# A change to a kernel

A Trainium2 kernel in raw Bass. Each change is traced through the code before it is run; then its result is given, and at the end why.

## The inputs

From the reference program:

~~~python
kernel_name = 'mk_xattn_ffn_d2_seqx_r8_369f1e'
~~~

The reference program's inputs, by name, type and shape:

~~~text
x: float32 [32, 64, 128]
ctx_1024: float32 [32, 64, 128]
mask_Bx1x1xS2_ff0: float32 [32, 1, 1, 64]
L0_xattn_w_q: float32 [128, 128]
L0_xattn_b_q: float32 [128]
L0_xattn_w_k: float32 [128, 128]
L0_xattn_b_k: float32 [128]
L0_xattn_w_v: float32 [128, 128]
L0_xattn_b_v: float32 [128]
L0_xattn_w_o: float32 [128, 128]
L0_xattn_b_o: float32 [128]
L0_ffn_shared_gate: float32 [128, 352]
L0_ffn_shared_up: float32 [128, 352]
L0_ffn_shared_down: float32 [352, 128]
L0_ffn_routed_gate: float32 [7, 128, 352]
L0_ffn_routed_up: float32 [7, 128, 352]
L0_ffn_routed_down: float32 [7, 352, 128]
L0_ffn_Wr: float32 [128, 7]
L0_ffn_routing_bias: float32 [7]
L1_xattn_tgt_bias: float32 [1, 1, 64, 64]
L1_xattn_src_wq: float32 [128, 128]
L1_xattn_src_bq: float32 [128]
L1_xattn_src_wk: float32 [128, 128]
L1_xattn_src_bk: float32 [128]
L1_xattn_src_wv: float32 [128, 128]
L1_xattn_src_bv: float32 [128]
L1_xattn_src_wo: float32 [128, 128]
L1_xattn_src_bo: float32 [128]
L1_xattn_tgt_wq: float32 [128, 128]
L1_xattn_tgt_bq: float32 [128]
L1_xattn_tgt_wk: float32 [128, 128]
L1_xattn_tgt_bk: float32 [128]
L1_xattn_tgt_wv: float32 [128, 128]
L1_xattn_tgt_bv: float32 [128]
L1_xattn_tgt_wo: float32 [128, 128]
L1_xattn_tgt_bo: float32 [128]
L1_xattn_lstm_w: float32 [384, 512]
L1_xattn_lstm_b: float32 [512]
L1_xattn_ffn_w1: float32 [128, 512]
L1_xattn_ffn_b1: float32 [512]
L1_xattn_ffn_w2: float32 [512, 128]
L1_xattn_ffn_b2: float32 [128]
L1_ffn_wg: float32 [128, 8]
L1_ffn_w1: float32 [8, 128, 512]
L1_ffn_b1: float32 [8, 512]
L1_ffn_w2: float32 [8, 512, 128]
L1_ffn_b2: float32 [8, 128]
~~~

## The kernel

This version passes the check below. Parts that the changes do not touch are left out, as marked.

~~~python
from contextlib import ExitStack
import concourse.bass as bass
import numpy as np
from concourse import mybir
F32 = mybir.dt.float32
U32 = mybir.dt.uint32
I32 = mybir.dt.int32
F32R = mybir.dt.float32r
ALU = mybir.AluOpType
ACT = mybir.ActivationFunctionType
AX = mybir.AxisListType
P = 128
D = 128
B, S = 32, 64
T = B * S
NT = T // P
H, DK = 16, 8
# ... lines 18 to 20 left out
E0, HID = 8, 352
NR = E0 - 1
CH = [(0, 128), (128, 128), (256, 96)]
QUAD = 4
NCH = E0 * HID // P
CHUNKS = [(4 * f + e, c) for f in range(E0 // QUAD) for e in range(QUAD) for c in range(3 if e < QUAD - 1 else 2)]
LAST = {e: max(a for a, (x, _) in enumerate(CHUNKS) if x == e) for e in range(E0)}
# ... lines 28 to 41 stand in the diff
NU0, NU1 = NT, 2 * NT
ROUTE_STEPS = 12
UNROLLED = 4
LAST_ROWS = 8
BIAS_COLS = 4
GROUPS = [(0, 4), (4, 8), (8, 11), (11, NT)]
ADDED_AT = [4 * hi + 7 for _, hi in GROUPS[:3]]
C_BQ, C_BK, C_BV = [0, 3, 6], [1, 4, 7], [2, 5, 8]
C_BO1, C_BO2 = 9, 10
C_LB, C_F1, C_B1 = 11, 15, 19
N_COLS = C_B1 + E1 * NF
def wait(eng, sem, value):
    if isinstance(value, int) and value <= 0:
        return
    eng.wait_ge(sem, value)
# ... lines 57 to 65 left out
def steps_of_tiles(eng, step):
    def four(g):
        for j in range(4):
            step(4 * g + j, j, 2 * g + j // 2)
    for g in range(UNROLLED):
        four(g)
# ... lines 72 to 77 stand in the diff
    with ExitStack() as ctx:
        def sb(name, shape, dt=F32):
            return ctx.enter_context(nc.sbuf_tensor(name, shape, dt))
        def psum(name, shape):
# ... lines 82 to 88 stand in the diff
        big = sb("big", [P, 4 * T])
        hT = [big[:, i * 1536:(i + 1) * 1536].rearrange("p (c t) -> p c t", c=3) for i in range(2)]
# ... lines 91 to 104 stand in the diff
        mean = sb("mean", [P, NT])
        var = sb("var", [P, NT])
        guess = sb("guess", [P, NT], I32)
        rstd = sb("rstd", [P, NT])
        nw = sb("nw", [P, NT])
        kvs = [sb(f"kvs{i}", [P, P]) for i in range(2)]
# ... lines 111 to 116 left out
        rs = [sb(f"rs{i}", [P, H]) for i in range(2)]
# ... lines 118 to 122 left out
        wu = sb("wu", [P, E0, HID])
        wd = sb("wd", [P, E0, 3, D])
# ... lines 125 to 129 left out
        cols = sb("cols", [P, N_COLS])
# ... lines 131 to 136 left out
        ident = sb("ident", [P, P])
# ... lines 138 to 141 left out
        before = small[:, 0:NR * NR]
        rev = small[:, NR * NR:NR * NR + E1]
        ebase = small[:, NR * NR + E1:]
        lg = sb("lg", [P, NT, 8])
        r1 = sb("r1", [P, NT, 8])
        r2 = sb("r2", [P, NT, 8])
        r3 = sb("r3", [P, NT, 8])
# ... lines 149 to 157 stand in the diff
        la = [sb(f"la{i}", [P, B]) for i in range(2)]
        lb = [sb(f"lb{i}", [P, B]) for i in range(2)]
        l_bias = sb("l_bias", [P, 4])
        lwo = [sb(f"lwo{u}", [P, 4 * P]) for u in range(2)]
        with ExitStack() as parts_only:
# ... lines 163 to 166 left out
            wuP = [part(f"wuP{i}", E0 * HID) for i in range(2)]
        b2r = sb("b2r", [P, E1, D])
        Hall = sb("Hall", [P, S, B])
        earlier = sb("earlier", [P, P])
        spent = wg[:, :, :].rearrange("p e k -> p (e k)")
        sums, sums_in = spent[:, 0:2 * P], spent[:, 2 * P:4 * P]
# ... lines 173 to 190 stand in the diff
            proj_done q_ready kexp_ready scores_done biased_done max_done soft_done exp_done
            mask_ready pt_done pt_copied pv_done recip_done norm_done ot_done ot_copied wo_done xo_ready resid_done
            v_copied fold_done fold_copied l_bias_ready kv_copied g_done g_copied xtm_copied bo_added b2_added x_mid_stored x_mid_loaded
# ... lines 194 to 207 stand in the diff
        def _(sp):
            sp.dma_start(X[:, :, :], io["x"].rearrange("(i p) d -> p i d", p=P)).then_inc(s["x_loaded"], 16)
            for dst, src in ((ident, "ident"), (cols, "cols"), (hm, "hm"), (small, "small"), (rows, "rows"),
                             (rb, "rb"), (sooner, "sooner"), (wr, "wr"), (wg1, "wg1"), (token, "token")):
                sp.dma_start(dst[:].rearrange("p a b -> p (a b)") if len(dst.shape) == 3 else dst[:, :],
                             io[src]).then_inc(s["consts_loaded"], 16)
            sp.dma_start(wat[:, :, :], io["wat"]).then_inc(s["attn_w_loaded"], 16)
            def ctx_tile(i, p):
                sp.dma_start(kvs[p][:, :], io["ctxT"][:, bass.ds(i * P, P)]).then_inc(kv_loaded[p], 16)
            def load0(n, p):
                wait(sp, s["proj_done"], n - 1)
                ctx_tile(n, p)
            load0(0, 0)
            sp.dma_start(lw[:, :, :], io["lw"]).then_inc(s["lstm_w_loaded"], 16)
            load0(1, 1)
            sp.dma_start(f1[:, :], io["f1"]).then_inc(s["lstm_w_loaded"], 16)
            sp.dma_start(wg[:, :, :], io["wg"]).then_inc(s["moe0_w_loaded"], 16)
            sp.dma_start(wu[:, :, :], io["wu"]).then_inc(s["moe0_w_loaded"], 16)
            for c in range(2):
                sp.dma_start(wd[:, :, c, :], io["wd"][:, c * P:c * P + P, :].rearrange("e p d -> p e d")
                             ).then_inc(s["moe0_w_loaded"], 16)
            sp.dma_start(wd[0:96, :, 2, :], io["wd"][:, 256:352, :].rearrange("e p d -> p e d")
                         ).then_inc(s["moe0_w_loaded"], 16)
            for n in range(2, NU0):
                load0(n, n % 2)
            for dst, src in ((f2[:, :, :], io["f2"].rearrange("(c p) d -> p c d", p=P)),
# ... lines 234 to 241 stand in the diff
            def expert_weights(e):
                sp.dma_start(w1s[:, bass.ds(e, 1), :].rearrange("p a f -> p (a f)"),
                             io["e1w1"][bass.ds(e * P, P), :]).then_inc(s["expert_w_loaded"], 16)
                sp.dma_start(w2s[:, bass.ds(e, 1), :, :].rearrange("p a c d -> p (a c) d"),
                             io["e1w2"][bass.ds(e * DFF, DFF), :].rearrange("(c p) d -> p c d", p=P)
                             ).then_inc(s["expert_w_loaded"], 16)
# ... lines 248 to 254 stand in the diff
            sp.wait_ge(s["acc_done"], GRP * E0 + 2)
            sp.dma_start(x_mid.rearrange("(i p) d -> p i d", p=P), X[:, :, :]).then_inc(s["x_mid_stored"], 16)
            ctx_again(4)
            expert_weights(0)
            ctx_again(5)
            sp.wait_ge(s["x_mid_stored"], 16)
            sp.wait_ge(s["ln_xn"], 3 * GRP)
            x_steps = x_mid.rearrange("(b i l) d -> l b i d", b=B, l=4)
            for l in range(4):
                sp.dma_start(X[32 * l:32 * l + 32, :, :], x_steps[l]).then_inc(s["x_mid_loaded"], 16)
            with sp.Fori(1, E1) as e:
                ctx_again(e + 5)
# ... lines 267 to 285 stand in the diff
            def link(ins):
                k[0] += 1
# ... lines 288 to 294 stand in the diff
                for h in range(2):
                    link(pool.memset(vblk[u][64 * h:64 * h + 64, :, :, h, DK:DK + 1], 1.0))
            pool.memset(c2[1][:, :], 0.0).then_inc(s["h_ready"], 1)
            pool.wait_ge(s["consts_loaded"], 16 * N_CONST)
            def scaled(ap, factor):
                link(pool.tensor_scalar(ap, ap, factor, None, ALU.mult))
# ... lines 301 to 307 left out
            pool.wait_ge(s["ln_xn"], GRP)
# ... lines 309 to 311 left out
            pool.wait_ge(s["moe0_w_loaded"], 16 * N_MOE)
# ... lines 313 to 317 left out
            def nlink(ins):
                tiny[0] += 1
                ins.then_inc(s["pool_newton"], 1)
                pool.wait_ge(s["pool_newton"], tiny[0])
# ... lines 322 to 340 left out
            def rows_of(dst, a, lo, hi):
# ... lines 342 to 345 left out
                if hi == 4:
                    last.then_inc(s["ln_xn"], 1)
# ... lines 348 to 361 left out
            def resid2(e):
                for u, (w, parts) in enumerate(((wg, wgP), (wu, wuP))):
                    resid(2 * e + u, u)
                    src, hi, lo = w[:, bass.ds(e, 1), :].rearrange("p a k -> p (a k)"), *(
                        part[:, bass.ds(e * HID, HID)] for part in parts)
                    pool.tensor_copy(hi, src).then_inc(s["w_rounded"], 1)
                    pool.wait_ge(s["w_rounded"], 2 * e + u + 1)
                    pool.tensor_tensor(lo, src, hi, ALU.subtract).then_inc(s["w_split"], 1)
# ... lines 370 to 377 left out
            pool.wait_ge(s["late_w_loaded"], 16 * N_LATE)
            pool.wait_ge(s["fold_done"], 2)
            pool.wait_ge(s["lstm_w_loaded"], 16 * N_LSTM)
# ... lines 381 to 386 left out
            def kv_copy(i):
                pool.wait_ge(s["proj_done"], NU0 + 2 * i)
                pool.tensor_copy(kvs[1][:, :], xnT[:, bass.ds(i * P, P)]).then_inc(s["kv_copied"], 1)
            def mask_copy(i, p):
                wait(pool, s["scores_done"], NU0 + 2 * i - 3 if not known(i, 0, 1) else 0)
                pool.tensor_copy(mrow[p][:, :], msk[:, bass.ds(i, 1), :].rearrange("p a s -> p (a s)")
                                 ).then_inc(s["mask_ready"], 1)
            def tile(i, p):
# ... lines 395 to 399 left out
                pool.tensor_copy(xtm.rearrange("p (t b) -> p b t", b=B)[:, bass.ds(2 * i, 2), :],
                                 xnT[:, bass.ds(i * P, P)].rearrange("p (b t) -> p b t", b=2)).then_inc(s["xtm_copied"], 1)
            mask_copy(0, 0)
            kv_copy(0)
            pool.wait_ge(s["down_done"], GRP * E0)
# ... lines 405 to 412 left out
            refine_of(12, NT)
            tile(3, 1)
            rows_of(xn_last, 12, 0, 4)
            with pool.Fori(2, NT // 2 - 3) as g:
                tile(2 * g, 0)
# ... lines 418 to 440 stand in the diff
                for _ in range(n):
                    pe.matmul(bank, warm[:, 0:P], warm[:, :], start=True, stop=True)
            pe.wait_ge(s["warm_ready"], 1)
            keep_warm(SC[:, 0, :], 18)
            pe.wait_ge(s["ln_newton"], 8)
            keep_warm(SC[:, 0, :], 8)
            pe.wait_ge(s["consts_loaded"], 16 * N_CONST)
            def rows_turned(m, bank):
                pe.wait_ge(s["ln_xn"], m + 1)
# ... lines 450 to 458 left out
            def proj(a, n, i, p):
# ... lines 460 to 469 left out
                wait(pe, s["kexp_ready"], n)
# ... lines 471 to 475 left out
            def scores(n, p, read_sem, read_count, masked=None, tile=None):
                pe.wait_ge(s["q_ready"], n + 1)
                pe.wait_ge(s["kexp_ready"], n + 1)
                wait(pe, s[read_sem], read_count)
# ... lines 480 to 491 left out
            def probs_t(n, p):
                wait(pe, s["pt_copied"], 2 * n)
# ... lines 494 to 508 left out
            def out_t(n, p):
                pe.wait_ge(s["norm_done"], n + 1)
                pe.transpose(MI[:, 0:P], on[p][:, :, :], ident[:, :]).then_inc(s["ot_done"], 1)
            for q in range(GRP):
                wait(pe, s["ln_evacuated"], q - 1)
# ... lines 514 to 516 left out
            pe.wait_ge(s["attn_w_loaded"], 16 * N_ATTN)
            pe.wait_ge(s["prep_done"], 1)
            pe.wait_ge(s["ln_evacuated"], GRP)
            def out0(n, p):
                pe.wait_ge(s["ot_copied"], n + 1)
                wait(pe, s["xo_ready"], n)
                pe.matmul(MI[:, P:2 * P], oT[p][:, :], wat[:, 0, :], start=True, stop=True).then_inc(s["wo_done"], 1)
# ... lines 524 to 627 left out
            def step1(m, v, i):
# ... lines 629 to 646 left out
                if isinstance(m, int) and 0 <= m - LAST_ROWS < 4:
                    pe.wait_ge(s["kexp_ready"], n + 3)
                    pe.wait_ge(s["ln_xn"], 3 * GRP)
# ... lines 650 to 658 left out
            pe.wait_ge(s["acc_done"], GRP * E0 + 2)
# ... lines 660 to 696 left out
            def ffn_in(i, c, bank):
                pe.matmul(bank, f1[:, c * P:c * P + P], Hall[:, 4 * i:4 * i + 4, :], start=True, stop=True
                          ).then_inc(s["f_done"], 1)
            def ffn_out(i, c, bank):
                pe.wait_ge(s["relu_done"], 4 * i + c + 1)
                last = pe.matmul(bank, F1T[i % 2][:, c, :], f2[:, c, :], start=(c == 0), stop=(c == 3))
                if c == 3:
                    last.then_inc(s["f2_done"], 1)
            def rows_t(a, lo, hi):
                pe.wait_ge(s["ln_xn"], 3 * GRP + a + 1)
# ... lines 707 to 713 stand in the diff
                for i in range(lo, hi):
                    o = 8 * (i - GROUPS[a][0])
                    last = pe.matmul(bank[:, o:o + 8], xnT[:, i * P:i * P + P], wg1[:, :], start=True, stop=True)
                if hi == GROUPS[a][1]:
                    last.then_inc(s["rows_logits"], 1)
            def lstm_step(k, kp, j, more):
# ... lines 720 to 744 left out
                for a in range(3):
                    lo, hi = GROUPS[a]
# ... lines 747 to 752 left out
                if k >= 2:
                    if j == 0:
                        wait(pe, s["f_added"], k - 2)
                    ffn_out(k - 2, j, PT[:, 0, 0:P])
                if k >= 1:
                    wait(pe, s["relu_done"], 4 * (k - 1) + j)
# ... lines 759 to 767 left out
            pe.wait_ge(s["h_ready"], S + 1)
            pe.wait_ge(s["o_done"], S - 1)
            for c in range(4):
                if c == 3:
                    pe.wait_ge(s["relu_done"], 4 * (NT - 1))
                ffn_in(NT - 1, c, SC[:, c, 0:P])
            pe.wait_ge(s["f_added"], NT - 2)
            for c in range(4):
                ffn_out(NT - 2, c, PT[:, 0, 0:P])
            for c in range(4):
                ffn_out(NT - 1, c, MI[:, 0:P])
            keep_warm(SC[:, 1, :], 12)
            rows_t(3, 11, NT)
            pe.wait_ge(s["last_evacuated"], 1)
# ... lines 782 to 788 stand in the diff
            pe.matmul(PJ[:, 0:P], sooner[:, :], hot, start=False, stop=False)
            pe.wait_ge(s["hot_copied"], 1)
            pe.matmul(MI[:, 0:2 * P], r4[:, :, :].rearrange("p i e -> p (i e)"), sums, start=True, stop=True
                      ).then_inc(s["sums_done"], 1)
            pe.wait_ge(s["sums_copied"], 1)
# ... lines 794 to 803 stand in the diff
                for c in range(NF):
                    if c % 2 == 0:
                        wait(pe, s["e1_relu_a"], 2 * e - 1 + c // 2)
                    else:
                        wait(pe, s["e1_relu_v"], 2 * e - 1 + c // 2)
                    pe.matmul(SC[:, c, 0:CAP], w1s[:, e, c * P:c * P + P], xsT[p][:, :], start=True, stop=True
                              ).then_inc(s["e1_done"], 1)
# ... lines 811 to 838 stand in the diff
                act.wait_ge(s["ln_transposed"], m + 1)
                if GRP <= m < 2 * GRP:
                    act.activation(xP[0][:, q * 512:q * 512 + 512], bank[:, :], ACT.Copy)
                act.activation(xnT[:, q * 512:q * 512 + 512], bank[:, :], ACT.Copy).then_inc(s["ln_evacuated"], 1)
            def q_copy(a, n, p):
                act.wait_ge(s["proj_done"], n + 1)
                act.activation(qT[p][:, :], PJ[:, 0:P], ACT.Identity, bias=cols[:, C_BQ[a]:C_BQ[a] + 1],
                               scale=QSCALE).then_inc(s["q_ready"], 1)
            def v_copy(n, v):
                wait(act, s["pv_done"], n - 3)
# ... lines 849 to 853 left out
            def exp(n, p):
                act.wait_ge(s["soft_done"], n + 1)
                act.activation(sc[p][:, :, :], sc[p][:, :, :], ACT.Exp).then_inc(s["exp_done"], 1)
            def pt_copy(n, p):
                for h in range(2):
                    act.wait_ge(s["pt_done"], 2 * n + 1 + h)
                    act.activation(PTs[p][:, 4 * h:4 * h + 4, :], PT[:, h, :].rearrange("p (c t) -> p c t", c=4),
                                   ACT.Copy).then_inc(s["pt_copied"], 1)
# ... lines 862 to 865 left out
            def otm_copy(n, u, i):
                act.wait_ge(s["ot_done"], n + 1)
                act.activation(otm[u].rearrange("p (t b) -> p b t", b=B)[:, bass.ds(2 * i, 2), :],
                               MI[:, 0:P].rearrange("p (b t) -> p b t", b=2), ACT.Identity,
                               bias=cols[:, C_BV[1 + u]:C_BV[1 + u] + 1]).then_inc(s["ot_copied"], 1)
            for q in range(GRP):
                rows_kept(q, TPB[q % 2])
            def xo_copy(n, p):
                act.wait_ge(s["wo_done"], n + 1)
                act.wait_ge(s["resid_done"], n + 1)
                act.activation(xo[p][:, :], MI[:, P:2 * P], ACT.Copy).then_inc(s["xo_ready"], 1)
# ... lines 877 to 903 left out
            def route_exp(a, b, count):
                act.wait_ge(s["route_step"], count)
                act.activation(r1[:, a:b, 0:NR], r1[:, a:b, 0:NR], ACT.Exp, scale=-1.0).then_inc(s["sig_ready"], 1)
            route_exp(0, 4, 2)
            for q in range(GRP):
                for a in range(NCH):
                    act.wait_ge(s["gate_done"], q * NCH + a + 1)
                    act.activation(sg[a % 2], SC[:, a % 2, :], ACT.Silu).then_inc(s["silu_done"], 1)
# ... lines 912 to 947 left out
            def g_copy(k, kp, g):
                act.wait_ge(s["g_done"], BLK * k + g + 1)
                act.activation(G[kp][:, :, g, :], SC[:, 2, 0:P].rearrange("p (t b) -> p t b", t=BLK), ACT.Identity,
                               bias=l_bias[:, g:g + 1]).then_inc(s["g_copied"], 1)
            def relu(i, c, bank):
                act.wait_ge(s["f_done"], 4 * i + c + 1)
                act.activation(F1T[i % 2][:, c, :], bank, ACT.Relu, bias=cols[:, C_F1 + c:C_F1 + c + 1]
                               ).then_inc(s["relu_done"], 1)
            def lstm_pair(g, more):
                for kp in range(2):
                    for j in range(BLK):
# ... lines 959 to 965 left out
                        else:
# ... lines 967 to 970 left out
                            act.activation(th[u][:, 3, :], [MI, PJ][u][:, 0:B], ACT.Tanh).then_inc(s["o_done"], 1)
# ... lines 972 to 974 left out
                        act.activation(tc[u][:, :], c2[u][:, :], ACT.Tanh, scale=0.5).then_inc(s["tc_done"], 1)
# ... lines 976 to 987 left out
            act.wait_ge(s["rows_transposed"], 4)
            act.activation(xnT[:, 11 * P:15 * P], PT[:, 1, :], ACT.Copy).then_inc(s["rows_evacuated"], 1)
            act.wait_ge(s["hot_turned"], 1)
            act.activation(r4[:, :, :].rearrange("p i e -> p (i e)"), PT[:, 0, 0:P], ACT.Copy).then_inc(s["hot_copied"], 1)
            act.wait_ge(s["gate_step"], 6)
            act.activation(r1[:, :, :], r1[:, :, :], ACT.Exp).then_inc(s["gexp_ready"], 1)
            def xin_copy(e, p):
# ... lines 995 to 1018 stand in the diff
            newton = [0]
            def link(ins):
                newton[0] += 1
                ins.then_inc(s["ln_newton"], 1)
                dve.wait_ge(s["ln_newton"], newton[0])
# ... lines 1024 to 1046 left out
            def stats(a, b):
                for i in range(a, b):
                    dve.bn_stats(st[:, i, :], X[:, i, :]).then_inc(s["ln_stats"], 1)
            def normalise(m):
                wait(dve, s["ln_transposed"], m - 1)
# ... lines 1052 to 1055 left out
                last.then_inc(s["ln_xn"], 1)
            def front(a, n, p):
                dve.wait_ge(s["q_ready"], n + 1)
                dve.wait_ge(s["v_copied"], n + 1)
                wait(dve, s["scores_done"], n - 1)
# ... lines 1061 to 1064 left out
            def soft(a, n, p, i):
# ... lines 1066 to 1069 left out
                if a < 2:
                    dve.tensor_reduce(mx[p][:, :].rearrange("p (r j) -> p r j", r=RG), ps, AX.X, ALU.max
                                      ).then_inc(s["max_done"], 1)
                    wait(dve, s["pt_done"], 2 * (n - 1))
                    dve.wait_ge(s["max_done"], n + 1)
                    dve.tensor_tensor(t4, ps, mx[p][:, :].rearrange("p (r j) -> p r j", r=RG).unsqueeze(3).broadcast_to(
                        [P, RG, HR, S]), ALU.subtract).then_inc(s["soft_done"], 1)
                else:
                    wait(dve, s["pt_done"], 2 * (n - 1))
# ... lines 1079 to 1081 left out
                    dve.tensor_reduce(mx[p][:, :], t, AX.X, ALU.max).then_inc(s["max_done"], 1)
# ... lines 1083 to 1085 left out
            def norm(n, p):
                dve.wait_ge(s["pv_done"], n + 1)
                o = MI[:, 0:18 * NC].rearrange("p (h d) -> p h d", h=H)
                dve.reciprocal(rs[p][:, :].unsqueeze(2), o[:, :, DK:DK + 1]).then_inc(s["recip_done"], 1)
                dve.wait_ge(s["recip_done"], n + 1)
                wait(dve, s["ot_done"], n - 1)
                dve.tensor_tensor(on[p][:, :, :], o[:, :, 0:DK], rs[p][:, :].unsqueeze(2).broadcast_to([P, H, DK]),
                                  ALU.mult).then_inc(s["norm_done"], 1)
# ... lines 1094 to 1115 left out
            dve.tensor_tensor(*(a[:, 0:512] for a in (xP[1], xnT, xP[0])), ALU.subtract).then_inc(s["x0_split"], 1)
# ... lines 1117 to 1162 left out
            def between(q, a):
# ... lines 1164 to 1179 left out
                    elif 6 <= a <= 10:
                        route(4, NT, 2, a - 5)
                if a == 9:
                    dve.wait_ge(s["acc_done"], q * E0 + 2)
                    stats(4 * q - 4, 4 * q)
# ... lines 1185 to 1191 stand in the diff
                def acc(e):
                    k = q * E0 + e
                    dve.wait_ge(s["down_done"], k + 1)
                    dve.wait_ge(s["acc_done"], k + 2)
                    if e == 0:
                        x4 = X[:, 4 * q:4 * q + 4, :].rearrange("p a d -> p (a d)")
                        dve.tensor_tensor(x4, PT[:, e % 2, :], x4, ALU.add).then_inc(s["acc_done"], 1)
# ... lines 1199 to 1227 left out
            dve.wait_ge(s["acc_done"], GRP * E0 + 2)
            stats(12, NT)
            dve.wait_ge(s["late_w_loaded"], 16 * N_LATE)
# ... lines 1231 to 1245 left out
            def add_tile(i, bank):
                dve.wait_ge(s["f2_done"], i + 1)
                xt = X[:, i, :]
                dve.tensor_tensor(xt, bank, xt, ALU.add).then_inc(s["f_added"], 1)
            def tile_stats(i):
# ... lines 1251 to 1257 stand in the diff
                src = PT[:, 1, :] if a < 3 else SC[:, 0, :]
                dve.wait_ge(s["rows_logits"], a + 1)
                dve.tensor_copy(lg[:, lo:hi, :], src[:, 0:8 * (hi - lo)].rearrange("p (i e) -> p i e", e=E1)
                                ).then_inc(s["rows_copied"], 1)
            def of_group(a, lo, hi, r):
                if r == 2:
                    dve.wait_ge(s["ln_stats"], 3 * NT + hi)
# ... lines 1265 to 1273 left out
                elif r == 10:
                    for i in range(lo + 2, hi):
                        last = row(i)
                    last.then_inc(s["ln_xn"], 1)
                elif r == 11:
                    dve.wait_ge(s["rows_transposed"], a + 1)
                    dve.tensor_copy(xnT[:, lo * P:hi * P], PT[:, 1, 0:(hi - lo) * P]).then_inc(s["rows_evacuated"], 1)
# ... lines 1281 to 1287 left out
            for t in range(S):
# ... lines 1289 to 1307 left out
                dve.scalar_tensor_tensor(Hall[:, t, :], th[u][:, 3, :], 1.0,
                                         tc[u][:, :], ALU.add, ALU.mult).then_inc(s["h_ready"], 1)
                if t < NT // 2:
                    x2 = X[:, 2 * t:2 * t + 2, :]
                    dve.tensor_tensor(x2, x2, rows[:, 1:2, :].broadcast_to([P, 2, D]), ALU.add).then_inc(s["b2_added"], 1)
# ... lines 1313 to 1330 left out
            last.then_inc(s["ln_xn"], 1)
            dve.wait_ge(s["rows_transposed"], 4)
            dve.tensor_copy(xnT[:, 15 * P:NT * P], PJ[:, 0:P]).then_inc(s["last_evacuated"], 1)
            copy_logits(3)
            k = [0]
            def link(ins):
                k[0] += 1
                ins.then_inc(s["gate_step"], 1)
                dve.wait_ge(s["gate_step"], k[0])
            def wide(v):
                return v[:, :].unsqueeze(2).broadcast_to([P, NT, E1])
            dve.wait_ge(s["rows_copied"], 4)
            link(dve.tensor_reduce(v1[:, :], lg[:, :, :], AX.X, ALU.max))
            link(dve.tensor_tensor(r2[:, :, :], lg[:, :, :], wide(v1), ALU.is_ge))
            link(dve.tensor_tensor(r2[:, :, :], r2[:, :, :], rev.unsqueeze(1).broadcast_to([P, NT, E1]), ALU.mult))
            link(dve.tensor_reduce(v2[:, :], r2[:, :, :], AX.X, ALU.max))
# ... lines 1347 to 1353 stand in the diff
            dve.wait_ge(s["gexp_ready"], 1)
# ... lines 1355 to 1384 stand in the diff
    import numpy as _np
    import concourse.bacc as _bacc
    from concourse import mybir as _mybir
    from concourse.bass_utils import run_bass_kernel_spmd as _run
    a = {k: _np.asarray(v) for k, v in inputs.items()}
    f = _np.float32
    io = {}
# ... lines 1392 to 1404 left out
        io[name] = _np.concatenate([a[f"L0_ffn_shared_{part}"][None], a[f"L0_ffn_routed_{part}"]]).transpose(
            1, 0, 2).reshape(D, E0 * HID)[:, order].reshape(D, E0, HID)
# ... lines 1407 to 1433 left out
    row = _np.arange(P)
    row_t, row_b = row // B, row % B
    io["earlier"] = (row_b[:, None] < row_b[None]).astype(f)
    io["same_b"] = (row_b[:, None] == row_b[None]).astype(f)
    io["sooner"] = io["same_b"] * (row_t[:, None] < row_t[None]).astype(f)
# ... lines 1439 to 1453 stand in the diff
        arr = _np.ascontiguousarray(arr)
        arrays[f"in_{name}"] = arr
        aps[name] = nc.dram_tensor(f"in_{name}", arr.shape, _mybir.dt.from_np(arr.dtype), kind="ExternalInput").ap()
    out = nc.dram_tensor("out_dram", (T, D), F32, kind="ExternalOutput").ap()
    build(nc, aps, out)
    r = _run(nc, [arrays], core_ids=[0])
    return r.results[0]["out_dram"].reshape(B, S, D)
~~~

## The check

Each version is built for the chip and then run in the instruction-level simulator with its race detector on. The run must end, and the outputs must be finite and agree with the reference within bounds. A version can fail by a data race, a semaphore race, a deadlock, NaN or inf, wrong values, a read of memory that it has not written, or a refusal by the build. The simulator fills memory that was never written with NaN and refuses most reads of bytes that still belong to an earlier tile.

## Change 1, to the kernel above

~~~diff
--- before.py
+++ after.py
@@ -28,14 +28,15 @@
 E1, DFF = 8, 512
 NF = DFF // P
 CAP = int(1.25 * T / E1)
-SL = [(0, 128), (128, 128), (256, 64)]
-NSLOT = E1 * CAP
-DR = D + 2
+NQ = E1 * CAP // P
 NOWHERE = 65536.0
+NO_TOKEN = 4096.0
+FIRST_BLOCK = 8389632.0
+TO_BLOCKS = FIRST_BLOCK + NOWHERE / P
 QSCALE = float(DK) ** -0.5
 EPS = 1e-5
 GRP = T // 512
-BURST = 28
+BURST = 10
 WARM_LSTM = 1
 BLK = 4
 NBLK = S // BLK
@@ -72,6 +73,11 @@
     with eng.Fori(UNROLLED, NU1 // 4 - 1) as g:
         four(g)
     four(NU1 // 4 - 1)
+def parts_of(e):
+    q = e * CAP // P
+    if e % 2 == 0:
+        return [(q, 0, 0, 128), (q + 1, 0, 128, 128), (q + 2, 0, 256, 64)]
+    return [(q, 64, 0, 64), (q + 1, 0, 64, 128), (q + 2, 0, 192, 128)]
 def known(v, *values):
     return isinstance(v, int) and v in values
 def build(nc, io, out):
@@ -82,7 +88,7 @@
             return ctx.enter_context(nc.psum_tensor(name, shape, F32))
         def sem(name):
             return ctx.enter_context(nc.semaphore(name))
-        slots_in = nc.dram_tensor("slots_in", (NSLOT, DR), F32, kind="Internal").ap()
+        rows_in = nc.dram_tensor("rows_in", (T, 2 * D), F32, kind="Internal").ap()
         x_mid = nc.dram_tensor("x_mid", (T, D), F32, kind="Internal").ap()
         X = sb("X", [P, NT, D])
         xnT = sb("xnT", [P, T])
@@ -91,14 +97,13 @@
         sg = [big[:, 3072 + i * 512:3584 + i * 512] for i in range(2)]
         hD = [big[:, 4096 + i * 512:4608 + i * 512] for i in range(2)]
         F1T = [big[:, 1024 + i * 512:1536 + i * 512].rearrange("p (c t) -> p c t", c=4) for i in range(2)]
-        XN = big[:, 4096:4096 + NT * DR].rearrange("p (i d) -> p i d", i=NT)
+        XN = big[:, 4096:4096 + NT * D].rearrange("p (i d) -> p i d", i=NT)
+        at_lane = big[:, 0:NT * P].rearrange("p (i l) -> p i l", i=NT)
         G = [big[:, i * 512:i * 512 + 512].rearrange("p (t g b) -> p t g b", t=BLK, g=4) for i in range(2)]
         xtm = big[:, 4096:6144]
         otm = [big[:, 6144:8192], big[:, 2048:4096]]
         ra, rbf = (big[:, 6144 + i * 1024:6144 + i * 1024 + NT * NR * NR].rearrange(
             "p (i e j) -> p i e j", i=NT, e=NR) for i in range(2))
-        xin = [big[:, i * 3 * DR:(i + 1) * 3 * DR].rearrange("p (c d) -> p c d", c=3) for i in range(E1)]
-        zeros = big[:, 0:NSLOT * DR // P]
         warm = sb("warm", [P, 512], mybir.dt.bfloat16)
         xn = [big[:, 5120 + i * 512:5632 + i * 512].rearrange("p (t d) -> p t d", t=4) for i in range(2)]
         st = sb("st", [P, NT, 6])
@@ -149,9 +154,9 @@
         r4 = sb("r4", [P, NT, 8])
         r5 = sb("r5", [P, NT, 8])
         v1, v2, v3, v4 = (sb(f"v{i}", [P, NT]) for i in range(1, 5))
-        slot = sb("slot", [P, NT], U32)
         token = sb("token", [P, NT])
-        home = sb("home", [P, E1, 3], U32)
+        home = sb("home", [P, NQ], U32)
+        gate = sb("gate", [P, NQ])
         th = [sb(f"th{i}", [P, 4, B]) for i in range(2)]
         tc = [sb(f"tc{i}", [P, B]) for i in range(2)]
         c2 = [sb(f"c2{i}", [P, B]) for i in range(2)]
@@ -173,18 +178,25 @@
         before_in, all_in = sums_in[:, 0:P], sums_in[:, P:2 * P]
         limit = spent[:, 4 * P:5 * P].rearrange("p (i e) -> p i e", i=NT)
         base = spent[0:1, 5 * P:7 * P]
+        lanes, blocks = spent[:, 9 * P:10 * P], spent[:, 10 * P:10 * P + NQ]
+        in_block, token_at, gate_at = (spent[:, a * P:a * P + NT * NQ].rearrange("p (i q) -> p i q", i=NT)
+                                       for a in (11, 14, 17))
+        dead_u = wu[:, :, :].rearrange("p e k -> p (e k)")
+        xin = ([dead_u[:, 256 * q:256 * q + 256] for q in range(11)]
+               + [wd[:, e, 0:2, :].rearrange("p c d -> p (c d)") for e in range(E0)] + [spent[:, 7 * P:9 * P]])
         xsT = [sb(f"xsT{i}", [P, CAP]) for i in range(2)]
         w1s = sb("w1s", [P, E1, DFF])
         w2s = sb("w2s", [P, E1, NF, D])
-        hE = [sb(f"hE{i}", [P, NF, CAP]) for i in range(2)]
+        hE = [sb("hE0", [P, NF, CAP]), sb("hE1", [P, NF, 64 + CAP])]
         xn_last = hE[1][:, :, :].rearrange("p c t -> p (c t)")[:, 0:512].rearrange("p (t d) -> p t d", t=4)
-        yo = [sb(f"yo{i}", [P, 3, D]) for i in range(2)]
         SC = psum("SC", [P, RG, 512])
         PJ = psum("PJ", [P, 512])
         PT = psum("PT", [P, 2, 512])
         MI = psum("MI", [P, 512])
         TPB = [MI, PJ]
-        names = """x_loaded consts_loaded expert_w_loaded attn_w_loaded moe0_w_loaded late_w_loaded lstm_w_loaded b2r_loaded zero_ready zero_stored warm_ready
+        def y_bank(e, j):
+            return SC[:, j, 0:P] if e == E1 - 1 else TPB[e % 2][:, j * P:j * P + P]
+        names = """x_loaded consts_loaded expert_w_loaded attn_w_loaded moe0_w_loaded late_w_loaded lstm_w_loaded b2r_loaded warm_ready
             prep_done prep_step
             ln_stats ln_newton ln_xn ln_transposed ln_evacuated logits_done logits_copied
             x0_split x_split w_rounded w_split
@@ -194,14 +206,14 @@
             route_step sig_ready route_done
             gate_done gu_done silu_done h_done down_done acc_done
             gates_done o_gate_done first_tanh tanh_done o_done ab_done c_done tc_done h_ready
-            f_done relu_done f2_done f_added rows_transposed rows_evacuated last_evacuated rows_logits rows_copied token_kept
-            gate_step gexp_ready onehot_ready hot_turned hot_copied sums_done sums_copied count_done slots_ready scattered pool_newton
+            f_done relu_done f2_done f_added rows_transposed rows_evacuated last_evacuated rows_logits rows_copied lead_ready
+            gate_step gexp_ready onehot_ready hot_turned hot_copied sums_done sums_copied count_done block_ready token_ready gate_ready lane_ready home_summed home_ready gate_summed gate_kept rows_stored pool_newton
             xin_transposed xin_copied e1_done e1_relu_a e1_relu_v e2_done y_biased y_ready
             out_stored""".split()
         s = {n: sem(n) for n in names}
         kv_loaded = [sem(f"kv_loaded{i}") for i in range(2)]
         xin_loaded = [sem(f"xin_loaded{i}") for i in range(E1)]
-        y_added = [sem(f"y_added{i}") for i in range(2)]
+        y_written = sem("y_written")
         N_CONST, N_ATTN, N_MOE, N_LATE, N_LSTM = 10, 1, 5, 6, 2
         block = ctx.enter_context(nc.Block())
         @block.sync
@@ -234,8 +246,6 @@
                              (msk[:, :, :], io["msk"]), (sel[:, :], io["sel"]),
                              (tb[0:64, :], io["tb"]), (tb[64:128, :], io["tb"]), (same_b[:, :], io["same_b"])):
                 sp.dma_start(dst, src).then_inc(s["late_w_loaded"], 16)
-            sp.wait_ge(s["zero_ready"], 1)
-            sp.dma_start(slots_in.rearrange("(p r) d -> p (r d)", p=P), zeros).then_inc(s["zero_stored"], 16)
             def ctx_again(i):
                 wait(sp, s["proj_done"], NU0 + 2 * i - 1)
                 ctx_tile(i, 0)
@@ -248,7 +258,8 @@
             ctx_again(0)
             sp.wait_ge(s["gu_done"], GRP * NCH)
             for dst, src in ((b2r[:, :, :], "b2r"), (earlier[:, :], "earlier"), (sums, "sums"), (base, "base"),
-                             (limit, "limit")):
+                             (limit, "limit"),
+                             (lanes, "lanes"), (blocks, "blocks")):
                 sp.dma_start(dst, io[src]).then_inc(s["b2r_loaded"], 16)
             for i in range(1, 4):
                 ctx_again(i)
@@ -267,19 +278,21 @@
                 expert_weights(e)
             for i in range(E1 + 5, NT):
                 ctx_again(i)
-            sp.wait_ge(s["f_added"], NT)
+            rows_steps = rows_in.rearrange("(b i l) d -> l b i d", b=B, l=4)
+            for a, (lo, hi) in enumerate(GROUPS):
+                sp.wait_ge(s["f_added"], hi)
+                for l in range(4):
+                    sp.dma_start(rows_steps[l][:, lo:hi, D:2 * D], X[32 * l:32 * l + 32, lo:hi, :]
+                                 ).then_inc(s["rows_stored"], 16)
+                sp.wait_ge(s["ln_xn"], 3 * GRP + a + 1)
+                for l in range(4):
+                    sp.dma_start(rows_steps[l][:, lo:hi, 0:D], XN[32 * l:32 * l + 32, lo:hi, :]
+                                 ).then_inc(s["rows_stored"], 16)
             out_steps = out.rearrange("(b i l) d -> l b i d", b=B, l=4)
             for l in range(4):
                 sp.dma_start(out_steps[l], X[32 * l:32 * l + 32, :, :]).then_inc(s["out_stored"], 16)
-            sp.wait_ge(s["scattered"], 16 * NT)
-            for e in range(E1):
-                rows_e = slots_in[e * CAP:(e + 1) * CAP, :]
-                sp.dma_start(xin[e][:, 0:2, :], rows_e[0:256, :].rearrange("(c p) d -> p c d", p=P)
-                             ).then_inc(xin_loaded[e], 16)
-                sp.dma_start(xin[e][0:64, 2, :], rows_e[256:CAP, :]).then_inc(xin_loaded[e], 16)
             sp.wait_ge(s["out_stored"], 64)
-            for u in range(2):
-                sp.wait_ge(y_added[u], 48 * E1 // 2)
+            sp.wait_ge(y_written, 16 * NQ)
         @block.gpsimd
         def _(pool):
             k = [0]
@@ -288,7 +301,6 @@
                 ins.then_inc(s["prep_step"], 1)
                 pool.wait_ge(s["prep_step"], k[0])
             pool.memset(warm[:, :], 0.0).then_inc(s["warm_ready"], 1)
-            pool.memset(zeros, 0.0).then_inc(s["zero_ready"], 1)
             for u in range(4):
                 link(pool.memset(vblk[u][:, :, :, :, :], 0.0))
             for u in range(4):
@@ -418,23 +430,26 @@
                 tile(2 * g + 1, 1)
             for i in range(NT - 6, NT):
                 tile(i, i % 2)
-            pool.wait_ge(s["f_added"], NT)
-            pool.tensor_copy(XN[:, :, D + 1:D + 2], token[:, :].unsqueeze(2)).then_inc(s["token_kept"], 1)
-            pool.wait_ge(s["slots_ready"], 1)
-            pool.wait_ge(s["zero_stored"], 16)
-            pool.wait_ge(s["token_kept"], 1)
-            for i in range(NT):
-                pool.indirect_dma_start(slots_in, bass.IndirectOffsetOnAxis(ap=slot[:, i:i + 1], axis=0),
-                                        XN[:, i, :], None, bounds_check=NSLOT - 1, oob_is_err=False
-                                        ).then_inc(s["scattered"], 16)
+            pool.memset(hE[1][:, 2:NF, 0:64], 0.0).then_inc(s["lead_ready"], 1)
+            pool.wait_ge(s["block_ready"], 1)
+            pool.tensor_tensor(token_at, in_block, token[:, :].unsqueeze(2).broadcast_to([P, NT, NQ]), ALU.mult
+                               ).then_inc(s["token_ready"], 1)
+            pool.tensor_tensor(gate_at, in_block, v1[:, :].unsqueeze(2).broadcast_to([P, NT, NQ]), ALU.mult
+                               ).then_inc(s["gate_ready"], 1)
+            pool.wait_ge(s["rows_stored"], 2 * 64 * len(GROUPS))
+            pool.wait_ge(s["home_ready"], 1)
+            for q in range(NQ):
+                pool.indirect_dma_start(xin[q], None, rows_in,
+                                        bass.IndirectOffsetOnAxis(ap=home[:, q:q + 1], axis=0),
+                                        bounds_check=T - 1, oob_is_err=False).then_inc(xin_loaded[q * P // CAP], 16)
             pool.wait_ge(s["out_stored"], 64)
             for e in range(E1):
-                p = e % 2
-                pool.wait_ge(s["y_ready"], e + 1)
-                for c, (_, w) in enumerate(SL):
-                    pool.indirect_dma_start(out, bass.IndirectOffsetOnAxis(ap=home[0:w, e, c:c + 1], axis=0),
-                                            yo[p][0:w, c, :], None, bounds_check=T - 1, oob_is_err=False,
-                                            compute_op=ALU.add).then_inc(y_added[p], 16)
+                for j, (q, _, _, w) in enumerate(parts_of(e)):
+                    if e % 2 == 1 or w == P:
+                        pool.wait_ge(s["y_ready"], 3 * e + j + 1)
+                        pool.indirect_dma_start(out, bass.IndirectOffsetOnAxis(ap=home[:, q:q + 1], axis=0),
+                                                xin[q][:, D:2 * D], None, bounds_check=T - 1, oob_is_err=False
+                                                ).then_inc(y_written, 16)
         @block.tensor
         def _(pe):
             def keep_warm(bank, n):
@@ -707,7 +722,7 @@
                 wait(pe, s["rows_copied"], a)
                 for i in range(lo, hi):
                     bank = PT[:, 1, (i - lo) * P:(i - lo) * P + P] if i - lo < 4 else PJ[:, 0:P]
-                    last = pe.transpose(bank, XN[:, i, 0:D], ident[:, :])
+                    last = pe.transpose(bank, XN[:, i, :], ident[:, :])
                 last.then_inc(s["rows_transposed"], 1)
             def rows_logits(a, lo, hi, bank):
                 pe.wait_ge(s["rows_evacuated"], a + 1)
@@ -782,7 +797,7 @@
             rows_logits(3, 11, NT, SC[:, 0, :])
             keep_warm(SC[:, 1, :], 5)
             hot = r3[:, :, :].rearrange("p i e -> p (i e)")
-            pe.wait_ge(s["b2r_loaded"], 80)
+            pe.wait_ge(s["b2r_loaded"], 112)
             pe.matmul(PJ[:, 0:P], base[:, 0:P], base[:, P:2 * P], start=True, stop=False)
             pe.wait_ge(s["onehot_ready"], 1)
             pe.transpose(PT[:, 0, 0:P], hot, ident[:, :]).then_inc(s["hot_turned"], 1)
@@ -794,10 +809,10 @@
             pe.matmul(PJ[:, 0:P], same_b[:, :], before_in, start=False, stop=False)
             pe.matmul(PJ[:, 0:P], earlier[:, :], all_in, start=False, stop=True).then_inc(s["count_done"], 1)
             def expert_in(e, p):
-                pe.wait_ge(xin_loaded[e], 32)
+                pe.wait_ge(xin_loaded[e], 32 if e % 2 else 48)
                 wait(pe, s["xin_copied"], e - 1)
-                for c, (o, w) in enumerate(SL):
-                    last = pe.transpose(PT[:, p, o:o + w], xin[e][0:w, c, 0:D], ident[0:w, 0:w])
+                for q, r, o, w in parts_of(e):
+                    last = pe.transpose(PT[:, p, o:o + w], xin[q][r:r + w, 0:D], ident[r:r + w, r:r + w])
                 last.then_inc(s["xin_transposed"], 1)
             def expert_mid(e, p):
                 pe.wait_ge(s["xin_copied"], e + 1)
@@ -811,28 +826,37 @@
             def expert_out(e, p):
                 pe.wait_ge(s["e1_relu_a"], 2 * e + 2)
                 pe.wait_ge(s["e1_relu_v"], 2 * e + 2)
-                wait(pe, s["y_biased"], e - 1)
-                for t, (o, w) in enumerate(SL):
+                wait(pe, s["y_ready"], 3 * e - 3)
+                for j, (_, r, _, w) in enumerate(parts_of(e)):
                     for c in range(NF):
-                        last = pe.matmul(TPB[p][0:w, t * P:t * P + P], hE[p][:, c, o:o + w], w2s[:, e, c, :],
+                        last = pe.matmul(y_bank(e, j)[0:r + w, :], hE[p][:, c, j * P:j * P + r + w], w2s[:, e, c, :],
                                          start=(c == 0), stop=(c == NF - 1))
-                last.then_inc(s["e2_done"], 1)
+                    last.then_inc(s["e2_done"], 1)
             def expert(e, p):
                 expert_mid(e, p)
                 if not (isinstance(e, int) and e == E1 - 1):
                     expert_in(e + 1, 1 - p)
                 expert_out(e, p)
-            pe.wait_ge(s["slots_ready"], 1)
-            with pe.Fori(0, 4) as _:
-                keep_warm(SC[:, 3, :], BURST)
+            pe.wait_ge(s["token_ready"], 1)
+            for i in range(NT):
+                if i % 4 == 0:
+                    pe.wait_ge(s["lane_ready"], i // 4 + 1)
+                last = pe.matmul(MI[:, 0:NQ], at_lane[:, i, :], token_at[:, i, :], start=(i == 0), stop=(i == NT - 1))
+            last.then_inc(s["home_summed"], 1)
+            pe.wait_ge(s["gate_ready"], 1)
+            for i in range(NT):
+                last = pe.matmul(PJ[:, 0:NQ], at_lane[:, i, :], gate_at[:, i, :], start=(i == 0), stop=(i == NT - 1))
+            last.then_inc(s["gate_summed"], 1)
+            keep_warm(SC[:, 3, :], BURST)
+            pe.wait_ge(s["lead_ready"], 1)
             pe.wait_ge(s["expert_w_loaded"], 2 * 16 * E1)
             expert_in(0, 0)
             for e in range(E1):
                 expert(e, e % 2)
         @block.scalar
         def _(act):
-            act.wait_ge(s["zero_ready"], 1)
-            act.activation(rs[0][:, 0:1], zeros[:, 0:1], ACT.Exp)
+            act.wait_ge(s["warm_ready"], 1)
+            act.activation(rs[0][:, 0:1], warm[:, 0:1], ACT.Exp)
             act.wait_ge(s["prep_done"], 1)
             def rows_kept(m, bank):
                 q = m % GRP
@@ -995,24 +1019,16 @@
                 act.wait_ge(s["xin_transposed"], e + 1)
                 act.activation(xsT[p][:, :], PT[:, p, 0:CAP], ACT.Copy).then_inc(s["xin_copied"], 1)
             def expert(e, p):
-                wait(act, s["e2_done"], e - 1)
+                wait(act, s["e2_done"], 3 * e - 3)
                 for c in (0, 2):
                     act.wait_ge(s["e1_done"], NF * e + c + 1)
-                    act.activation(hE[p][:, c, :], SC[:, c, 0:CAP], ACT.Relu,
+                    act.activation(hE[p][:, c, 64 * p:64 * p + CAP], SC[:, c, 0:CAP], ACT.Relu,
                                    bias=cols[:, bass.ds(C_B1 + NF * e + c, 1)]).then_inc(s["e1_relu_a"], 1)
                 if not (isinstance(e, int) and e == E1 - 1):
                     xin_copy(e + 1, 1 - p)
-            def y_scale(e, p):
-                act.wait_ge(s["y_biased"], e + 1)
-                for c, (_, w) in enumerate(SL):
-                    last = act.activation(yo[p][0:w, c, :], yo[p][0:w, c, :], ACT.Copy, scale=xin[e][0:w, c, D:D + 1])
-                last.then_inc(s["y_ready"], 1)
             xin_copy(0, 0)
             for e in range(E1):
                 expert(e, e % 2)
-                if e:
-                    y_scale(e - 1, (e - 1) % 2)
-            y_scale(E1 - 1, (E1 - 1) % 2)
         @block.vector
         def _(dve):
             dve.wait_ge(s["x_loaded"], 16)
@@ -1185,7 +1201,6 @@
                 root_of(4 * q - 4, 4 * q, a)
                 if a == 15:
                     normalise(2 * GRP + q - 1)
-            dve.wait_ge(s["zero_stored"], 16)
             dve.sem_inc(s["acc_done"], 2)
             route(0, 4, 1, 0)
             for q in range(GRP):
@@ -1251,7 +1266,7 @@
                 dve.wait_ge(s["f_added"], i + 1)
                 dve.bn_stats(st[:, i, :], X[:, i, :]).then_inc(s["ln_stats"], 1)
             def row(i):
-                return dve.tensor_scalar(XN[:, i, 0:D], X[:, i, :], mean[:, i:i + 1], rstd[:, i:i + 1],
+                return dve.tensor_scalar(XN[:, i, :], X[:, i, :], mean[:, i:i + 1], rstd[:, i:i + 1],
                                          ALU.subtract, ALU.mult)
             def copy_logits(a):
                 lo, hi = GROUPS[a]
@@ -1347,7 +1362,7 @@
             dve.tensor_tensor(r3[:, :, :], r2[:, :, :], wide(v2), ALU.is_equal).then_inc(s["onehot_ready"], 1)
             link(dve.tensor_tensor(r1[:, :, :], lg[:, :, :], wide(v1), ALU.subtract))
             dve.wait_ge(s["onehot_ready"], 1)
-            dve.wait_ge(s["b2r_loaded"], 80)
+            dve.wait_ge(s["b2r_loaded"], 112)
             link(dve.tensor_tensor(limit[:, :, :], limit[:, :, :], r3[:, :, :], ALU.mult))
             dve.wait_ge(s["sums_done"], 1)
             dve.tensor_copy(sums_in, MI[:, 0:2 * P]).then_inc(s["sums_copied"], 1)
@@ -1355,30 +1370,44 @@
             link(dve.tensor_reduce(v2[:, :], r1[:, :, :], AX.X, ALU.add))
             link(dve.reciprocal(v3[:, :], v2[:, :]))
             link(dve.tensor_reduce(v1[:, :], r1[:, :, :], AX.X, ALU.max))
-            link(dve.tensor_tensor(XN[:, :, D:D + 1], v1[:, :].unsqueeze(2), v3[:, :].unsqueeze(2), ALU.mult))
+            link(dve.tensor_tensor(v1[:, :], v1[:, :], v3[:, :], ALU.mult))
             dve.wait_ge(s["count_done"], 1)
             rank = PJ[:, 0:P].rearrange("p (i e) -> p i e", i=NT)
             link(dve.tensor_tensor(r5[:, :, :], rank, limit[:, :, :], ALU.is_lt))
-            link(dve.scalar_tensor_tensor(r5[:, :, :], rank, -NOWHERE, r5[:, :, :], ALU.add, ALU.mult))
+            link(dve.scalar_tensor_tensor(r5[:, :, :], rank, -NOWHERE - P // 2, r5[:, :, :], ALU.add, ALU.mult))
             link(dve.tensor_reduce(v4[:, :], r5[:, :, :], AX.X, ALU.add))
-            dve.tensor_scalar(slot[:, :], v4[:, :], NOWHERE, None, ALU.add).then_inc(s["slots_ready"], 1)
+            link(dve.tensor_scalar(v2[:, :], v4[:, :], 1.0 / P, TO_BLOCKS, ALU.mult, ALU.add))
+            link(dve.tensor_scalar(v3[:, :], v2[:, :], TO_BLOCKS, None, ALU.subtract))
+            dve.tensor_tensor(in_block, v2[:, :].unsqueeze(2).broadcast_to([P, NT, NQ]),
+                              blocks.unsqueeze(1).broadcast_to([P, NT, NQ]), ALU.is_equal).then_inc(s["block_ready"], 1)
+            link(dve.scalar_tensor_tensor(v3[:, :], v3[:, :], -float(P), v4[:, :], ALU.mult, ALU.add))
+            for i in range(0, NT, 4):
+                dve.tensor_tensor(at_lane[:, i:i + 4, :], lanes.unsqueeze(1).broadcast_to([P, 4, P]),
+                                  v3[:, i:i + 4].unsqueeze(2).broadcast_to([P, 4, P]), ALU.is_equal
+                                  ).then_inc(s["lane_ready"], 1)
+            dve.wait_ge(s["home_summed"], 1)
+            dve.tensor_scalar(home[:, :], MI[:, 0:NQ], NO_TOKEN, None, ALU.add).then_inc(s["home_ready"], 1)
+            dve.wait_ge(s["gate_summed"], 1)
+            dve.tensor_copy(gate[:, :], PJ[:, 0:NQ]).then_inc(s["gate_kept"], 1)
             def expert(e, p):
-                dve.wait_ge(xin_loaded[e], 32)
-                dve.tensor_scalar(home[:, e, 0:2], xin[e][:, 0:2, D + 1], NOWHERE, None, ALU.add)
-                dve.tensor_scalar(home[0:64, e, 2:3], xin[e][0:64, 2, D + 1:D + 2], NOWHERE, None, ALU.add)
-                wait(dve, s["e2_done"], e - 1)
+                wait(dve, s["e2_done"], 3 * e - 3)
                 for c in (1, 3):
                     dve.wait_ge(s["e1_done"], NF * e + c + 1)
-                    dve.tensor_scalar(hE[p][:, c, :], SC[:, c, 0:CAP], cols[:, bass.ds(C_B1 + NF * e + c, 1)], 0.0,
-                                      ALU.add, ALU.max).then_inc(s["e1_relu_v"], 1)
-                dve.wait_ge(s["e2_done"], e + 1)
-                wait(dve, y_added[p], 48 * (e // 2))
-                bias = b2r[:, bass.ds(e, 1), :]
-                dve.tensor_tensor(yo[p][:, 0:2, :], TPB[p][:, 0:2 * P].rearrange("p (c d) -> p c d", c=2),
-                                  bias.broadcast_to([P, 2, D]), ALU.add)
-                dve.tensor_tensor(yo[p][0:64, 2:3, :], TPB[p][0:64, 2 * P:3 * P].unsqueeze(1), bias[0:64, :, :],
-                                  ALU.add).then_inc(s["y_biased"], 1)
-            dve.wait_ge(s["b2r_loaded"], 80)
+                    dve.tensor_scalar(hE[p][:, c, 64 * p:64 * p + CAP], SC[:, c, 0:CAP],
+                                      cols[:, bass.ds(C_B1 + NF * e + c, 1)], 0.0, ALU.add, ALU.max
+                                      ).then_inc(s["e1_relu_v"], 1)
+                dve.wait_ge(xin_loaded[e], 32 if e % 2 else 48)
+                for q, r, _, w in parts_of(e):
+                    y = xin[q][r:r + w, D:2 * D]
+                    dve.scalar_tensor_tensor(y, b2r[r:r + w, e, :], gate[r:r + w, q:q + 1], y, ALU.mult, ALU.add
+                                             ).then_inc(s["y_biased"], 1)
+                dve.wait_ge(s["y_biased"], 3 * e + 3)
+                for j, (q, r, _, w) in enumerate(parts_of(e)):
+                    y = xin[q][r:r + w, D:2 * D]
+                    dve.wait_ge(s["e2_done"], 3 * e + (j + 1 if e == E1 - 1 else 3))
+                    dve.scalar_tensor_tensor(y, y_bank(e, j)[r:r + w, :], gate[r:r + w, q:q + 1], y,
+                                             ALU.mult, ALU.add).then_inc(s["y_ready"], 1)
+            dve.wait_ge(s["gate_kept"], 1)
             for e in range(E1):
                 expert(e, e % 2)
 def kernel(**inputs):
@@ -1439,15 +1468,17 @@
     turned = _np.arange(P)
     same_e = (turned[:, None] % E1 == turned[None] % E1)
     io["sums"] = _np.concatenate([same_e & (turned[:, None] // E1 < turned[None] // E1), same_e], axis=1).astype(f)
-    io["base"] = _np.concatenate([_np.ones(P), (turned % E1) * CAP])[None].astype(f)
+    io["base"] = _np.concatenate([_np.ones(P), (turned % E1) * CAP + 0.5])[None].astype(f)
     io["limit"] = _np.broadcast_to(((turned % E1 + 1) * CAP).reshape(1, NT, E1), (P, NT, E1)).astype(f)
+    io["lanes"] = _np.broadcast_to((_np.arange(P) - P / 2 + 0.5)[None], (P, P)).astype(f)
+    io["blocks"] = _np.broadcast_to((_np.arange(NQ) + FIRST_BLOCK)[None], (P, NQ)).astype(f)
     io["hm"] = ((_np.arange(P)[:, None] // DK) % HR == _np.arange(HR)[None]).astype(f)
     e = _np.arange(NR)
     io["small"] = _np.broadcast_to(_np.concatenate(
         [(e[None, :] < e[:, None]).astype(f).ravel(), (E1 - _np.arange(E1)).astype(f),
          (_np.arange(E1) * CAP).astype(f)])[None], (P, NR * NR + 2 * E1))
     slot_row, slot_tile = _np.arange(P)[:, None], _np.arange(NT)[None]
-    io["token"] = ((slot_row % B) * S + 4 * slot_tile + slot_row // B - NOWHERE).astype(f)
+    io["token"] = ((slot_row % B) * S + 4 * slot_tile + slot_row // B - NO_TOKEN).astype(f)
     nc = _bacc.Bacc("TRN2", target_bir_lowering=False, num_devices=1)
     arrays, aps = {}, {}
     for name, arr in io.items():
~~~

### Trace

1. The diff in order.
   - Constants: `SL`, `NSLOT`, `DR` go; `NQ` = 2560/128 = 20, `NO_TOKEN`, `FIRST_BLOCK`, `TO_BLOCKS` come; `BURST` is 10.
   - `parts_of(e)` maps an expert to blocks of 128 slots.
   - DRAM `rows_in` (T, 256) replaces `slots_in`.
   - `XN` has a pitch of 128; `at_lane` is `big[:, 0:2048]`; `zeros` and the old `xin` go.
   - `home` is [P,20], `gate` is new, `slot` goes.
   - `spent` gains `lanes`, `blocks`, `in_block`, `token_at`, `gate_at`; `xin` moves into `wu`, `wd`, `wg`.
   - `hE[1]` is 64 columns wider; `yo` goes; `y_bank` is new.
   - SP: two more b2r loads, row stores by group, no slot loads.
   - Pool: lead memset, two products, 20 gathers, 20 plain scatters.
   - PE: 32 selection matmuls, new transposes, per-part `e2_done`.
   - ACT: warm-up from `warm`, shifted relu, no `y_scale`.
   - DVE: block and lane arithmetic, `home`, `gate`, in-place y.
   - Host: `base` +0.5, `lanes`, `blocks`, `token` − 4096.

2. Block map. e=0: q=0, parts (0,0,0,128), (1,0,128,128), (2,0,256,64). e=1: 320//128=2, parts (2,64,0,64), (3,0,64,128), (4,0,192,128). e=7: q=17, blocks 17, 18, 19. Every half block has one owner, and 20 blocks are covered.

3. Layout. `wu` has 8·352 = 2816 columns = 11·256, so 11 tiles; `wd[:, e, 0:2, :]` gives 8; `spent[:, 7P:9P]` gives 1: 20. In `spent` (22P): base ends at 7P, xin[19] ends at 9P, lanes at 10P, blocks at 10P+20, in_block 11P–13.5P, token_at 14P–16.5P, gate_at 17P–19.5P. No overlap. SBUF: `hE[1]` adds 1024 B, `yo` frees 3072 B; no growth.

4. Can an empty slot read unwritten bytes? An out-of-bounds gather index leaves the old contents. `wu[:, :, :]` and `wg[:, :, :]` are loaded whole and `wd[:, :, c, :]` for c in 0, 1 on all partitions, so the leftovers are finite weights. The row is never scattered, since its home is 4096 > T−1. Closed.

5. Are those weights dead by then? SP waits `gu_done >= GRP*NCH` before loading into `spent`; Pool waits `down_done >= GRP*E0` long before the gathers. Closed.

6. Slot arithmetic. PJ holds slot+0.5. `is_lt` limit: 319.5 < 320 holds, 320.5 does not; an unchosen expert has limit 0. v4 = slot+0.5−65600, exact at a spacing of 2^-7. TO_BLOCKS = 8389632+512 = 8390144, where fp32 spacing is 1. Slot 0: sum 8389631.504 rounds to 8389632, block 0. Slot 127: 8389632.496, block 0. Slot 128: 8389632.504, block 1. Slot 2559: 8389651.496, block 19. Then v3 = block−512, and −128·v3+v4 = lane−63.5, equal to `lanes`. Dropped: v4 = 0, block 512, v3 = 0, and no lane is 0. Each dependent step is linked.

7. Selection matmuls. K is the token partition, M the lane, N the block; 16 tiles accumulate in MI, then 16 in PJ. Token−4096 lies in −4096..−2049; adding 4096 restores it, and an empty slot gives 4096. PE waits `lane_ready` 1, 2, 3, 4 at i = 0, 4, 8, 12, and DVE increments four times. Old MI was read before `sums_copied`; old PJ (rank) was read by linked ops before `block_ready`, which gates Pool's `token_ready` and `gate_ready`. DVE reads MI while PE writes PJ, different banks. Could PE overwrite PJ before `gate` is copied? expert_out(1) waits `e1_relu_v >= 4`, which DVE reaches only after `gate_kept`. Ordered.

8. `at_lane` covers G and F1T. DVE reaches it after the last `add_tile`, whose `f2_done` needs the last F1T read, and after `count_done`, later on PE's in-order stream than the G reads. `XN` row i now covers columns 128i..128i+127, lower than 130i; those are xtm steps 4i..4i+3, consumed no later than the old ones. Closed.

9. Row stores. For each group SP waits `f_added >= hi` (4, 8, 11, 16), then `ln_xn >= 3*GRP+a+1`, the same count PE's `rows_t` uses. Does a later write touch X? `b2_added` ends at t = 7 on DVE, ahead of the ffn additions that begin with block 2; nothing printed writes X after its addition. Increments: 4·8·16 = 512, and Pool waits 2·64·4 = 512. Row index b·64+4i+l matches `token`.

10. Gather counts. q·128//320 gives 0,0,0,1,1,2,2,2,3,3,...: 48 for even, 32 for odd, as waited. The odd expert's shared block (q=2) is counted under expert 0, whose full count PE and DVE waited earlier. The Trainium skill's DMA page says only the full total proves landing; each wait is for the full total.

11. Transposes. For r=64, `xin[q][64:128, 0:D]` pairs with `ident[64:128, 64:128]`, both starting at 64; output is [128,64] at PT columns 0..63. Parts 64..191 and 192..319 follow. The start partition is legal by the skill's TensorE page.

12. Odd expert hidden tile: slot s sits at column 64+s. j=0 reads 0:128, so output rows 64:128 are slots 0..63; j=1 reads 128:256, slots 64..191; j=2 reads 256:384. Who wrote columns 0:64? c=2,3: the memset, with `lead_ready`. c=0 flat 0:64 and c=1 flat 384:448 lie in `xn_last` (0:512), finite rows that Pool's `rows_of` wrote after the MoE stage. The memset starts at flat 768, clear of `xn_last`. Rows 0:64 of that output are not read. Closed.

13. Reuse. hE[p] at e waits `e2_done >= 3e-3`, expert e−2 complete. TPB[p] waits `y_ready >= 3e-3`, the same. DVE waits 3e+3 before reading a shared bank, so no same-bank write is in flight. For e=7, y goes to SC banks 0..2 after `e1_relu_a` and `e1_relu_v` reach 16, so every SC read is over; DVE then waits 22, 23, 24 on separate banks.

14. y in place: b2·gate + x, `y_biased` waited at 3e+3, then PSUM·gate + y. PE reads columns 0:D, DVE writes D:2D. SBUF operands start at the same partition r. Scatter: even e does j=0,1; odd does three; block 2 leaves at `y_ready >= 4`, after both halves (3 and 4). 20·16 = 320 matches `y_written`. `out_stored >= 64` precedes all, and tokens are distinct since routing is top-1.

15. Removed waits: `zero_stored` and `zero_ready` guarded only `zeros` and the zero fill of `slots_in` ahead of its scatters, all of which are gone. ACT's warm-up waits `warm_ready`, and `warm` is written by that memset. `b2r_loaded` is 7·16 = 112 at both remaining waits. A cycle? PE expert(e) needs ACT's copy e−1 and DVE's y of e−2, both earlier work. None.

16. Forecast: nothing found fails. The riskiest new access is PE's read of the 64 lead columns of `hE[1]`, closed by `pe.wait_ge(s["lead_ready"], 1)` and by `xn_last` covering the other two chunks. The version should pass.

Verdict before the run: it passes the check (chance of passing: 85 in 100).

### Result

The version passed the check. It also gave the right result on a Trainium2 chip.

## Why change 1 passed

A near version failed with a data race:

~~~text
PsumBankConflict: PSUM bank conflict (core 0): DVE READ(MI) and the earlier PE WRITE(MI) both use PSUM bank 7, partitions 0-31, and nothing orders them: the earlier instruction is PE instruction #3728 and engine DVE is only synchronized with PE instructions through #3724.
Prior Instruction I-5371 :  PE Matmult out=[dt.float32@MI_set+128:[[512, 128], [1, 128]]] in=[dt.float32@w2s_set+384:[[4096, 128], [1, 128]], dt.float32@hE0_set+1088:[[1280, 128], [1, 128]]] start_tensor_calc=False stop_tensor_calc=True tile_size=(128, 128) tile_position=(0, 0)  update:S[e2_done]++1
[cut]
~~~

From that version to this one:

~~~diff
--- before.py
+++ after.py
@@ -32,5 +32,6 @@
 NOWHERE = 65536.0
 NO_TOKEN = 4096.0
-TO_BLOCKS = 8388608.0 + NOWHERE / P
+FIRST_BLOCK = 8389632.0
+TO_BLOCKS = FIRST_BLOCK + NOWHERE / P
 QSCALE = float(DK) ** -0.5
 EPS = 1e-5
@@ -194,4 +195,6 @@
         MI = psum("MI", [P, 512])
         TPB = [MI, PJ]
+        def y_bank(e, j):
+            return SC[:, j, 0:P] if e == E1 - 1 else TPB[e % 2][:, j * P:j * P + P]
         names = """x_loaded consts_loaded expert_w_loaded attn_w_loaded moe0_w_loaded late_w_loaded lstm_w_loaded b2r_loaded warm_ready
             prep_done prep_step
@@ -827,5 +830,5 @@
                 for j, (_, r, _, w) in enumerate(parts_of(e)):
                     for c in range(NF):
-                        last = pe.matmul(TPB[p][0:r + w, j * P:j * P + P], hE[p][:, c, j * P:j * P + r + w], w2s[:, e, c, :],
+                        last = pe.matmul(y_bank(e, j)[0:r + w, :], hE[p][:, c, j * P:j * P + r + w], w2s[:, e, c, :],
                                          start=(c == 0), stop=(c == NF - 1))
                     last.then_inc(s["e2_done"], 1)
@@ -1402,6 +1405,6 @@
                 for j, (q, r, _, w) in enumerate(parts_of(e)):
                     y = xin[q][r:r + w, D:2 * D]
-                    dve.wait_ge(s["e2_done"], 3 * e + j + 1)
-                    dve.scalar_tensor_tensor(y, TPB[p][r:r + w, j * P:j * P + P], gate[r:r + w, q:q + 1], y,
+                    dve.wait_ge(s["e2_done"], 3 * e + (j + 1 if e == E1 - 1 else 3))
+                    dve.scalar_tensor_tensor(y, y_bank(e, j)[r:r + w, :], gate[r:r + w, q:q + 1], y,
                                              ALU.mult, ALU.add).then_inc(s["y_ready"], 1)
             dve.wait_ge(s["gate_kept"], 1)
@@ -1469,5 +1472,5 @@
     io["limit"] = _np.broadcast_to(((turned % E1 + 1) * CAP).reshape(1, NT, E1), (P, NT, E1)).astype(f)
     io["lanes"] = _np.broadcast_to((_np.arange(P) - P / 2 + 0.5)[None], (P, P)).astype(f)
-    io["blocks"] = _np.broadcast_to((_np.arange(NQ) + 8388608.0)[None], (P, NQ)).astype(f)
+    io["blocks"] = _np.broadcast_to((_np.arange(NQ) + FIRST_BLOCK)[None], (P, NQ)).astype(f)
     io["hm"] = ((_np.arange(P)[:, None] // DK) % HR == _np.arange(HR)[None]).astype(f)
     e = _np.arange(NR)
~~~

The easiest place to break is the read of expert output while PE still fills the same bank. In the near version DVE waited `3 * e + j + 1` and read `TPB[p]` for part j while PE wrote part j+1 into other columns of that bank.

The message fits expert 0. `w2s_set+384` is e=0, c=3, and `hE0_set+1088` is 3·320+128, so c=3, j=1. The write lands at `MI_set+128`. DVE is synchronized through #3724, four matmuls before #3728, so it had only the first part's `e2_done`; the reader is likely the j=0 `scalar_tensor_tensor`.

The deciding rule is in the message and the Trainium skill's PSUM page: two engines may not touch one bank and quadrant at once, disjoint columns included. The diff also moves the block base to `FIRST_BLOCK`, which is a separate repair that the message does not concern: with the old base the sum for slot 0 is 8388607.504, below 2^23, where fp32 spacing is 0.5, so it rounds to 8388607.5 and matches no block.

Here `3 * e + (j + 1 if e == E1 - 1 else 3)` makes DVE wait for all three parts when they share a bank. Only expert 7 keeps the per-part wait, and `y_bank` gives it `SC[:, j, 0:P]`, one bank per part. Those banks are free because `expert_out` first waits `e1_relu_a` and `e1_relu_v` to 16. The next writer of a `TPB` bank waits `y_ready` at 3e−3, which covers the reads of expert e−2.

The trace in hindsight. The forecast was right. Step 13 decided it: full wait at 3e+3 on a shared bank, and waits 22, 23, 24 only on separate SC banks. The slot arithmetic, the 48 and 32 gather counts, 512 stored-row increments, 112 and 320 recount correctly. One detail of step 15 is wrong: `expert_mid(e)` waits `xin_copied` at e+1, so PE needs ACT's copy of expert e (issued in ACT's turn for e−1), and `expert_out(e)` also needs the relus of expert e. Neither closes a cycle, so its conclusion stands. Steps 8 and 9 leaned partly on left-out lines for the last reads of `xtm` and the order of additions to `X`; step 12 did so for the full write of `xn_last`. The pass settles these doubts for the simulator, and the correct chip result agrees. The final step named the `lead_ready` columns as the riskiest access, while the near run shows the bank sharing closed in step 13 to be where it did break.

To carry over. When one completion count is split into a count per part so that a consumer can start early, check that the parts still being written lie in other PSUM banks (or quadrants) than the part being read; different columns are not enough.
